# A change to a kernel

A Trainium2 kernel in Tile for eight cores. Each change is traced through the code before it is run; then its result is given, and at the end why.

## The inputs

From the reference program:

~~~python
kernel_name = 'mk_decoder_preln_d1_seqx_r4_664bbf'
~~~

The reference program's inputs, by name, type and shape, before any split over the cores:

~~~text
x: bfloat16 [32, 128, 1024]
ctx_4096: bfloat16 [32, 128, 1024]
L0_attn_attn_qkvw: bfloat16 [1024, 3072]
L0_attn_attn_qkvb: bfloat16 [3072]
L0_attn_attn_ow: bfloat16 [1024, 1024]
L0_attn_attn_ob: bfloat16 [1024]
L0_ffn_weight: bfloat16 [1024, 1024]
L0_ffn_bias: bfloat16 [1024]
~~~

## The kernel

This version passes the check below. Lines that stand in the diff are not repeated here, as marked.

~~~python
import math
import concourse.bass as bass
import concourse.tile as tile
from concourse import mybir
from concourse.kernels.custom_comms.mesh import tile_mesh_allgather_device
from concourse.masks import make_identity
# ... lines 7 to 20 stand in the diff
    x, cx = ins["x"], ins["ctx_4096"]
    qkvw, qkvb = ins["L0_attn_attn_qkvw"], ins["L0_attn_attn_qkvb"]
    ow, ob = ins["L0_attn_attn_ow"], ins["L0_attn_attn_ob"]
    fw, fb = ins["L0_ffn_weight"], ins["L0_ffn_bias"]
# ... lines 25 to 264 stand in the diff
~~~

## The check

Each version is built for the chip and then run in the instruction-level simulator with its race detector on. The run must end, and the outputs must be finite and agree with the reference within bounds. A version can fail by a data race, a semaphore race, a deadlock, NaN or inf, wrong values, a read of memory that it has not written, or a refusal by the build. The simulator fills memory that was never written with NaN and refuses most reads of bytes that still belong to an earlier tile. Tile gives a tile its slot at its first write; tiles of one tag take their slots in the order in which the code first writes them, while other ready work may be reordered; a deadlock over slots is found when the kernel is built.

## Change 1, to the kernel above

~~~diff
--- before.py
+++ after.py
@@ -7,14 +7,129 @@
 BF = mybir.dt.bfloat16
 F32 = mybir.dt.float32
 I16 = mybir.dt.int16
+I32 = mybir.dt.int32
 AF = mybir.ActivationFunctionType
 OP = mybir.AluOpType
 AX = mybir.AxisListType
 NB = 4
 MAGIC = 12582912.0
+SEED_S = 16.0 ** (-1.0 / 9.0)
+SEED = float(0x5F3759DF) + math.log2(SEED_S) * 2.0 ** 23
 def input_shard_spec():
     sh = (("core_a", "core_b", "hbm"), None, None)
     return {"x": sh, "ctx_4096": sh}
+class H:
+    def __init__(self, pool, shape, dt, name, tag=None, bufs=None):
+        self.pool, self.shape, self.dt, self.name, self.tag, self.bufs = pool, shape, dt, name, tag, bufs
+        self.ap = None
+        self.users = []
+        self.writers, self.readers = [], []
+    def __call__(self):
+        if self.ap is None:
+            kw = dict(tag=self.tag, bufs=self.bufs) if self.tag else {}
+            self.ap = self.pool.tile(self.shape, self.dt, name=self.name, **kw)
+        return self.ap
+class Op:
+    pass
+class Plan:
+    HOP = 130.0
+    def __init__(self):
+        self.ops = []
+    def add(self, eng, cost, fn, r=(), w=(), bias=0.0, after=()):
+        o = Op()
+        o.eng, o.cost, o.fn, o.bias = eng, cost, fn, bias
+        deps = list(after)
+        for h in r:
+            deps += h.writers
+            h.readers.append(o)
+        for h in w:
+            deps += h.writers + h.readers
+            if h in r:
+                deps = [d for d in deps if d is not o]
+            h.writers, h.readers = [o], []
+        o.deps = [d for d in dict.fromkeys(deps) if d is not o]
+        o.tiles = [h for h in dict.fromkeys([*r, *w]) if h.tag]
+        for h in o.tiles:
+            h.users.append(o)
+        o.idx = len(self.ops)
+        self.ops.append(o)
+        return o
+    def schedule(self):
+        succ = {o: [] for o in self.ops}
+        for o in self.ops:
+            for d in o.deps:
+                succ[d].append(o)
+        for o in reversed(self.ops):
+            o.level = o.cost + max((s.level + self.HOP for s in succ[o]), default=0.0)
+        for o in self.ops:
+            o.prio = o.level + o.bias
+            o.left = len(o.deps)
+            o.ready = 0.0
+        slots, held, pending = {}, {}, {}
+        for o in self.ops:
+            for h in o.tiles:
+                slots.setdefault(h.tag, [0.0] * h.bufs)
+                pending[h] = len(h.users)
+        free = {}
+        avail = {}
+        for o in self.ops:
+            avail.setdefault(o.eng, [])
+            free.setdefault(o.eng, 0.0)
+            if not o.left:
+                avail[o.eng].append(o)
+        order = []
+        while len(order) < len(self.ops):
+            best = None
+            for e, lst in avail.items():
+                for o in lst:
+                    t = max(free[e], o.ready)
+                    need = {}
+                    for h in o.tiles:
+                        if h not in held:
+                            need[h.tag] = need.get(h.tag, 0) + 1
+                    for tag, n in need.items():
+                        s = sorted(slots[tag])
+                        if len(s) < n:
+                            t = None
+                            break
+                        t = max(t, s[n - 1])
+                    if t is None:
+                        continue
+                    key = (t, -o.prio)
+                    if best is None or key < best[0]:
+                        best = (key, o, t)
+            assert best is not None, "no operation can run"
+            _, o, t = best
+            avail[o.eng].remove(o)
+            for h in o.tiles:
+                if h not in held:
+                    slots[h.tag].remove(min(slots[h.tag]))
+                    held[h] = True
+            end = t + o.cost
+            o.start, o.end = t, end
+            free[o.eng] = end
+            order.append(o)
+            for h in o.tiles:
+                pending[h] -= 1
+                h.last = max(getattr(h, "last", 0.0), end)
+                if not pending[h]:
+                    slots[h.tag].append(h.last + self.HOP)
+            for s in succ[o]:
+                s.left -= 1
+                hop = self.HOP if s.eng != o.eng or o.eng != "PE" else 0.0
+                s.ready = max(s.ready, end + hop)
+                if not s.left:
+                    avail[s.eng].append(s)
+        order.sort(key=lambda o: (o.start, o.idx))
+        return order
+def dve(n, mode=1, ptr=0):
+    return n / mode / 0.96 + 68 + 62 * ptr
+def act(n, ptr=0):
+    return n / 1.2 + 52 + 93 * ptr
+def pool(n, cyc=1.0):
+    return n * cyc / 1.2 + 220
+def pe(n, cols):
+    return n * (cols / 1.95 + 2.5)
 def kernel(tc, ins, outs):
     nc = tc.nc
     out = outs[0]
@@ -25,240 +140,282 @@
     wv = qkvw.rearrange("(ko p) n -> p ko n", p=128)
     owv = ow.rearrange("(ko p) n -> p ko n", p=128)
     outv = out.rearrange("(r b) p f -> b p r f", b=NB)
+    P = Plan()
+    add = P.add
     with tc.tile_pool(name="sb", bufs=1) as sb, tc.tile_pool(name="ps", bufs=1, space=bass.MemoryType.PSUM) as ps:
-        qp_cm = tc.tile_pool(name="qp", bufs=1)
-        qp = qp_cm.__enter__()
-        def psum_mm():
-            return ps.tile([128, 512], F32, name="mm", tag="mm", bufs=2)
-        def psum_sc():
-            return ps.tile([128, 4, 128], F32, name="sc", tag="sc", bufs=4)
-        def psum_tp():
-            return ps.tile([128, 8, 128], BF, name="tp", tag="tp", bufs=2)
-        xs = [sb.tile([128, 1024], BF, name=f"x{b}") for b in range(NB)]
+        def MM():
+            return H(ps, [128, 512], F32, "mm", "mm", 6)
+        def TP():
+            return H(ps, [128, 8, 128], BF, "tp", "tp", 2)
+        def S(shape, dt, name, tag=None, bufs=None):
+            return H(sb, shape, dt, name, tag, bufs)
+        def load(dst, src, kb, name):
+            return add("SP", max(kb * 1024 / 330.0, 600.0), lambda: nc.sync.dma_start(out=dst()[:], in_=src), w=[dst], bias=1e6)
+        xs = [S([128, 1024], BF, f"xin{b}") for b in range(NB)]
+        wq = [[S([128, 8, 256], BF, "wq", "big", 12) for i in range(2)] for j in range(6)]
+        cs = [S([128, 1024], BF, f"c{b}") for b in range(NB)]
+        owt = [S([128, 8, 512], BF, f"owt{h}") for h in range(2)]
+        wns = [S([128, 1024], BF, "wn", "wn", 3) for o in range(8)]
+        qb16, bvb, obb, fbb = S([16, 128], BF, "qb16"), S([128, 1024], BF, "bvb"), S([128, 1024], BF, "obb"), S([128, 1024], BF, "fbb")
+        def load_w(j):
+            for i in range(2):
+                c = 512 * j + 256 * i
+                load(wq[j][i], wv[:, :, c:c + 256], 512, "w")
+        load(xs[0], x[0, :, :], 256, "x")
+        load_w(4)
+        load(bvb, qkvb[2048:3072].partition_broadcast(128), 256, "b")
+        load(xs[1], x[1, :, :], 256, "x")
+        load(xs[2], x[2, :, :], 256, "x")
+        load(xs[3], x[3, :, :], 256, "x")
+        load_w(5)
+        load(qb16, qkvb[0:2048].rearrange("(j p) -> j p", p=128), 4, "b")
+        load_w(0)
+        load_w(2)
+        load_w(1)
+        load_w(3)
         for b in range(NB):
-            nc.sync.dma_start(out=xs[b][:], in_=x[b, :, :])
-        wq = [qp.tile([128, 8, 512], BF, name=f"wq{j}") for j in range(6)]
-        qb16 = sb.tile([16, 128], BF, name="qb16")
-        nc.scalar.dma_start(out=qb16[:], in_=qkvb[0:2048].rearrange("(j p) -> j p", p=128))
-        bvb = sb.tile([128, 1024], BF, name="bvb")
-        nc.scalar.dma_start(out=bvb[:], in_=qkvb[2048:3072].partition_broadcast(128))
-        for j in (4, 5, 0, 2, 1, 3):
-            nc.sync.dma_start(out=wq[j][:], in_=wv[:, :, 512 * j:512 * j + 512])
-        obb = sb.tile([128, 1024], BF, name="obb")
-        nc.scalar.dma_start(out=obb[:], in_=ob[:].partition_broadcast(128))
-        fbb = sb.tile([128, 1024], BF, name="fbb")
-        nc.scalar.dma_start(out=fbb[:], in_=fb[:].partition_broadcast(128))
-        cs = [sb.tile([128, 1024], BF, name=f"c{b}") for b in range(NB)]
+            load(cs[b], cx[b, :, :], 256, "c")
+        load(obb, ob[:].partition_broadcast(128), 256, "b")
+        for h in range(2):
+            load(owt[h], owv[:, :, 512 * h:512 * h + 512], 1024, "ow")
+        load(fbb, fb[:].partition_broadcast(128), 256, "b")
+        for o in range(8):
+            load(wns[o], fw[128 * o:128 * o + 128, :], 256, "fw")
+        ident = S([128, 128], BF, "ident")
+        add("Pool", 500, lambda: make_identity(nc, ident()[:]), w=[ident], bias=1e6)
+        col4, sel = S([128, 32], F32, "col4"), S([128, 4, 128], BF, "sel")
+        add("DVE", dve(128), lambda: nc.vector.tensor_reduce(out=col4()[:], in_=ident()[:].rearrange("p (g c) -> p c g", g=4), axis=AX.X, op=OP.add), r=[ident], w=[col4])
+        add("DVE", dve(512), lambda: nc.vector.tensor_copy(out=sel()[:], in_=col4()[:, 0:4].unsqueeze(2).to_broadcast([128, 4, 128])), r=[col4], w=[sel])
+        bqk = S([128, 16], F32, "bqk")
+        tb = TP()
+        add("PE", 100, lambda: nc.tensor.transpose(tb()[:, 0, 0:16], qb16()[:], ident()[0:16, 0:16]), r=[qb16, ident], w=[tb])
+        add("DVE", dve(16), lambda: nc.vector.tensor_copy(out=bqk()[:], in_=tb()[:, 0, 0:16]), r=[tb], w=[bqk])
+        nms = [S([128, 4, 32], BF, f"nm{i}") for i in range(4)]
+        for t in nms:
+            add("Pool", 200, lambda t=t: nc.gpsimd.memset(t()[:], 0.0), w=[t], bias=1e5)
+        vs = [S([128, 32, 33], BF, f"v{b}") for b in range(NB)]
+        for t in vs:
+            add("Pool", 150, lambda t=t: nc.gpsimd.memset(t()[:, :, 32:33], 1.0), w=[t], bias=1e5)
+        def rsqrt(mv, bias):
+            ve, y0, w0, y1, w1, rs = [S([128, 1], I32 if n == "y0" else F32, n, n, 4) for n in ("ve", "y0", "w0", "y1", "w1", "rs")]
+            def fn():
+                s2, s6 = SEED_S ** 2, SEED_S ** 6
+                y = y0()[:].bitcast(F32)
+                nc.vector.tensor_scalar(out=ve()[:], in0=mv()[:, 1:2], scalar1=1e-5, scalar2=None, op0=OP.add)
+                nc.vector.tensor_scalar(out=y0()[:], in0=ve()[:].bitcast(I32), scalar1=-0.5, scalar2=SEED, op0=OP.mult, op1=OP.add)
+                nc.vector.scalar_tensor_tensor(out=w0()[:], in0=y, scalar=ve()[:], in1=y, op0=OP.mult, op1=OP.mult)
+                nc.vector.scalar_tensor_tensor(out=y1()[:], in0=w0()[:], scalar=-3.0 * s2, in1=y, op0=OP.add, op1=OP.mult)
+                nc.vector.scalar_tensor_tensor(out=w1()[:], in0=y1()[:], scalar=ve()[:], in1=y1()[:], op0=OP.mult, op1=OP.mult)
+                nc.vector.scalar_tensor_tensor(out=rs()[:], in0=w1()[:], scalar=-12.0 * s6, in1=y1()[:], op0=OP.add, op1=OP.mult)
+            add("DVE", 1250, fn, r=[mv], w=[ve, y0, w0, y1, w1, rs], bias=bias)
+            return rs
+        def ln(xin, bias):
+            st, mv = S([128, 2, 6], F32, "st", "st", 4), S([128, 2], F32, "mv", "mv", 4)
+            def f():
+                for i in range(2):
+                    nc.vector.bn_stats(out=st()[:, i, :], in_=xin()[:, 512 * i:512 * i + 512])
+                nc.vector.bn_aggr(out=mv()[:], in_=st()[:])
+            add("DVE", 1500, f, r=[xin], w=[st, mv], bias=bias)
+            return mv, rsqrt(mv, bias)
+        def transpose8(src, bias):
+            t = TP()
+            def f():
+                for k in range(8):
+                    nc.tensor.transpose(t()[:, k, :], src()[:, 128 * k:128 * k + 128], ident()[:])
+            add("PE", pe(8, 128), f, r=[src, ident], w=[t], bias=bias)
+            return t
+        def BI(b):
+            return (NB - 1 - b) * 16000.0
+        xnTa = S([128, 8, 512], BF, "xnTa")
+        xnTs = [H(None, None, None, f"xnTs{b}") for b in range(NB)]
         for b in range(NB):
-            nc.sync.dma_start(out=cs[b][:], in_=cx[b, :, :])
-        owt = sb.tile([128, 8, 1024], BF, name="owt")
-        nc.sync.dma_start(out=owt[:], in_=owv)
-        ident = sb.tile([128, 128], BF, name="ident")
-        make_identity(nc, ident[:])
-        epst = sb.tile([128, 1], F32, name="epst")
-        nc.vector.memset(epst[:], 1e-5)
-        col4 = sb.tile([128, 32], F32, name="col4")
-        nc.vector.tensor_reduce(out=col4[:], in_=ident[:].rearrange("p (g c) -> p c g", g=4), axis=AX.X, op=OP.add)
-        sel = sb.tile([128, 4, 128], BF, name="sel")
-        nc.vector.tensor_copy(out=sel[:], in_=col4[:, 0:4].unsqueeze(2).to_broadcast([128, 4, 128]))
-        tb = psum_tp()
-        nc.tensor.transpose(tb[:, 0, 0:16], qb16[:], ident[0:16, 0:16])
-        bqk = sb.tile([128, 16], F32, name="bqk")
-        nc.vector.tensor_copy(out=bqk[:], in_=tb[:, 0, 0:16])
-        nms = []
-        for i in range(4):
-            t = sb.tile([128, 4, 32], BF, name=f"nm{i}")
-            nc.gpsimd.memset(t[:], 0.0)
-            nms.append(t)
-        vs = []
-        for b in range(NB):
-            t = sb.tile([128, 32, 33], BF, name=f"v{b}")
-            nc.gpsimd.memset(t[:, :, 32:33], 1.0)
-            vs.append(t)
-        def ln_stats(xin):
-            st = sb.tile([128, 2, 6], F32, name="st", tag="st", bufs=3)
-            for i in range(2):
-                nc.vector.bn_stats(out=st[:, i, :], in_=xin[:, 512 * i:512 * i + 512])
-            mv = sb.tile([128, 2], F32, name="mv", tag="mv", bufs=3)
-            nc.vector.bn_aggr(out=mv[:], in_=st[:])
-            lv = sb.tile([128, 1], F32, name="lv", tag="lv", bufs=3)
-            nc.scalar.activation(out=lv[:], in_=mv[:, 1:2], func=AF.Ln, bias=epst[:])
-            rs = sb.tile([128, 1], F32, name="rs", tag="rs", bufs=3)
-            nc.scalar.activation(out=rs[:], in_=lv[:], func=AF.Exp, scale=-0.5)
-            return mv, rs
-        def nbias(mv, rs):
-            nb = sb.tile([128, 1], F32, name="nb", tag="nb", bufs=3)
-            nc.vector.scalar_tensor_tensor(out=nb[:], in0=mv[:, 0:1], scalar=-1.0, in1=rs[:], op0=OP.mult, op1=OP.mult)
-            return nb
-        def transpose8(src):
-            t = psum_tp()
-            for k in range(8):
-                nc.tensor.transpose(t[:, k, :], src[:, 128 * k:128 * k + 128], ident[:])
-            return t
-        xnT = qp.tile([128, 8, 512], BF, name="xnT")
-        xobs = []
-        for b in range(NB):
-            mv, rs = ln_stats(xs[b])
-            xn = sb.tile([128, 1024], BF, name="xn", tag="xn", bufs=2)
-            nc.vector.tensor_scalar(out=xn[:], in0=xs[b][:], scalar1=mv[:, 0:1], scalar2=rs[:], op0=OP.subtract, op1=OP.mult)
-            t = transpose8(xn)
-            nc.scalar.copy(out=xnT[:, :, 128 * b:128 * b + 128], in_=t[:])
-        for b in range(NB):
-            for h in range(2):
-                p = psum_mm()
-                for k in range(8):
-                    nc.tensor.matmul(p[:], lhsT=xnT[:, k, 128 * b:128 * b + 128], rhs=wq[4 + h][:, k, :], start=(k == 0), stop=(k == 7))
-                nc.vector.tensor_tensor(
-                    out=vs[b][:, 16 * h:16 * h + 16, 0:32],
-                    in0=p[:].rearrange("p (h d) -> p h d", d=32),
-                    in1=bvb[:, 512 * h:512 * h + 512].rearrange("p (h d) -> p h d", d=32), op=OP.add)
-        ctxs = [sb.tile([128, 1024], BF, name=f"ctx{b}") for b in range(NB)]
+            mv, rs = ln(xs[b], 1e5)
+            xn = S([128, 1024], BF, "xn", "mid", 10)
+            add("DVE", dve(1024, 4, 2), lambda b=b, xn=xn, mv=mv, rs=rs: nc.vector.tensor_scalar(out=xn()[:], in0=xs[b]()[:], scalar1=mv()[:, 0:1], scalar2=rs()[:], op0=OP.subtract, op1=OP.mult),
+                r=[xs[b], mv, rs], w=[xn], bias=1e5)
+            t = transpose8(xn, 1e5)
+            add("ACT", act(1024), lambda b=b, t=t: nc.scalar.copy(out=xnTa()[:, :, 128 * b:128 * b + 128], in_=t()[:]), r=[t], w=[xnTs[b]], bias=1e5)
+        for h in range(2):
+            for b in range(NB):
+                p = MM()
+                def f(b=b, h=h, p=p):
+                    for i in range(2):
+                        for k in range(8):
+                            nc.tensor.matmul(p()[:, 256 * i:256 * i + 256], lhsT=xnTa()[:, k, 128 * b:128 * b + 128], rhs=wq[4 + h][i]()[:, k, :], start=(k == 0), stop=(k == 7))
+                add("PE", pe(16, 256), f, r=[xnTs[b], *wq[4 + h]], w=[p], bias=5e4)
+                add("DVE", dve(512), lambda b=b, h=h, p=p: nc.vector.tensor_tensor(
+                    out=vs[b]()[:, 16 * h:16 * h + 16, 0:32], in0=p()[:].rearrange("p (h d) -> p h d", d=32),
+                    in1=bvb()[:, 512 * h:512 * h + 512].rearrange("p (h d) -> p h d", d=32), op=OP.add), r=[p, bvb], w=[vs[b]], bias=5e4)
+        ctxs = [S([128, 1024], BF, f"ctx{b}") for b in range(NB)]
         sc_scale = 1.0 / math.sqrt(32.0)
+        s_ops = {}
         def attention(b, half, QT, KT):
+            bias = BI(b)
             qs = slice(128 * b, 128 * b + 128)
             nm = nms[(2 * b + half) % 4]
-            ss = [psum_sc() for _ in range(4)]
-            for c in range(4):
-                for g in range(4):
-                    r = slice(32 * g, 32 * g + 32)
-                    nc.tensor.matmul(ss[g][:, c, :], lhsT=QT[r, c, qs], rhs=KT[r, c, qs], start=True, stop=True)
+            ss = [MM() for _ in range(4)]
+            def v4(p):
+                return p()[:].rearrange("p (c k) -> p c k", c=4)
+            def f_s():
+                for c in range(4):
+                    for g in range(4):
+                        r = slice(32 * g, 32 * g + 32)
+                        nc.tensor.matmul(v4(ss[g])[:, c, :], lhsT=QT[c]()[r, qs], rhs=KT[c]()[r, qs], start=True, stop=True)
+            s_ops[half, b] = add("PE", 600, f_s, r=[*QT, *KT], w=ss, bias=bias)
             for g in range(4):
-                nc.vector.tensor_reduce(out=nm[:, g, 0:4], in_=ss[g][:], axis=AX.X, op=OP.max, negate=True)
-            t = psum_tp()
-            nc.tensor.transpose(t[:, 0, :], nm[:].rearrange("p g c -> p (g c)"), ident[:])
-            nmT = sb.tile([128, 128], BF, name="nmT", tag="nmT", bufs=2)
-            nc.vector.tensor_copy(out=nmT[:], in_=t[:, 0, :])
-            ts = [psum_sc() for _ in range(4)]
-            for c in range(4):
-                for g in range(4):
-                    r = slice(32 * g, 32 * g + 32)
-                    nc.tensor.matmul(ts[g][:, c, :], lhsT=KT[r, c, qs], rhs=QT[r, c, qs], start=True, stop=False)
-                for g in range(4):
-                    r = slice(32 * g, 32 * g + 32)
-                    nc.tensor.matmul(ts[g][:, c, :], lhsT=sel[r, c, :], rhs=nmT[r, :], start=False, stop=True)
-            pts = []
+                add("DVE", dve(512), lambda g=g: nc.vector.tensor_reduce(out=nm()[:, g, 0:4], in_=v4(ss[g]), axis=AX.X, op=OP.max, negate=True), r=[ss[g]], w=[nm], bias=bias)
+            t = TP()
+            add("PE", 170, lambda: nc.tensor.transpose(t()[:, 0, :], nm()[:].rearrange("p g c -> p (g c)"), ident()[:]), r=[nm, ident], w=[t], bias=bias)
+            nmT = S([128, 128], BF, "nmT", "nmT", 3)
+            add("DVE", dve(128, 2), lambda: nc.vector.tensor_copy(out=nmT()[:], in_=t()[:, 0, :]), r=[t], w=[nmT], bias=bias)
+            ts = [MM() for _ in range(4)]
+            def f_t():
+                for c in range(4):
+                    for g in range(4):
+                        r = slice(32 * g, 32 * g + 32)
+                        nc.tensor.matmul(v4(ts[g])[:, c, :], lhsT=KT[c]()[r, qs], rhs=QT[c]()[r, qs], start=True, stop=False)
+                    for g in range(4):
+                        r = slice(32 * g, 32 * g + 32)
+                        nc.tensor.matmul(v4(ts[g])[:, c, :], lhsT=sel()[r, c, :], rhs=nmT()[r, :], start=False, stop=True)
+            add("PE", 1100, f_t, r=[*QT, *KT, sel, nmT], w=ts, bias=bias)
+            pts = [S([128, 4, 128], BF, "pt", "pt", 12) for _ in range(4)]
             for g in range(4):
-                pt = sb.tile([128, 4, 128], BF, name="pt", tag="pt", bufs=12)
-                nc.scalar.activation(out=pt[:], in_=ts[g][:], func=AF.Exp, scale=sc_scale)
-                pts.append(pt)
-            cv = ctxs[b][:].rearrange("p (c g d) -> p g c d", g=4, d=32)
+                add("ACT", act(512), lambda g=g: nc.scalar.activation(out=pts[g]()[:], in_=v4(ts[g]), func=AF.Exp, scale=sc_scale), r=[ts[g]], w=[pts[g]], bias=bias)
             for gp in range(2):
-                a = ps.tile([128, 2, 4, 33], F32, name="av", tag="mm", bufs=2)
-                for gi in range(2):
-                    for c in range(4):
-                        g = 2 * gp + gi
-                        hd = 4 * (4 * half + c) + g
-                        nc.tensor.matmul(a[:, gi, c, :], lhsT=pts[g][:, c, :], rhs=vs[b][:, hd, :], start=True, stop=True)
-                rc = sb.tile([128, 2, 4, 1], F32, name="rc", tag="rc", bufs=4)
-                nc.vector.reciprocal(out=rc[:], in_=a[:, :, :, 32:33])
-                nc.vector.tensor_tensor(
-                    out=cv[:, 2 * gp:2 * gp + 2, 4 * half:4 * half + 4, :], in0=a[:, :, :, 0:32],
-                    in1=rc[:].to_broadcast([128, 2, 4, 32]), op=OP.mult)
+                a = H(ps, [128, 2, 4, 33], F32, "av", "tp", 2)
+                def f_av(gp=gp, a=a):
+                    for gi in range(2):
+                        for c in range(4):
+                            g = 2 * gp + gi
+                            nc.tensor.matmul(a()[:, gi, c, :], lhsT=pts[g]()[:, c, :], rhs=vs[b]()[:, 4 * (4 * half + c) + g, :], start=True, stop=True)
+                add("PE", 350, f_av, r=[pts[2 * gp], pts[2 * gp + 1], vs[b]], w=[a], bias=bias)
+                rc = S([128, 2, 4, 1], F32, "rc", "rc", 4)
+                def f_n(gp=gp, a=a, rc=rc):
+                    nc.vector.reciprocal(out=rc()[:], in_=a()[:, :, :, 32:33])
+                    cv = ctxs[b]()[:].rearrange("p (c g d) -> p g c d", g=4, d=32)
+                    nc.vector.tensor_tensor(out=cv[:, 2 * gp:2 * gp + 2, 4 * half:4 * half + 4, :], in0=a()[:, :, :, 0:32], in1=rc()[:].to_broadcast([128, 2, 4, 32]), op=OP.mult)
+                add("DVE", 550, f_n, r=[a], w=[rc, ctxs[b]], bias=bias)
         for half in range(2):
-            QT = qp.tile([128, 4, 512], BF, name="QT", tag="QT", bufs=2)
-            KT = qp.tile([128, 4, 512], BF, name="KT", tag="KT", bufs=2)
+            QT = [S([128, 512], BF, f"QT{half}{c}") for c in range(4)]
+            KT = [S([128, 512], BF, f"KT{half}{c}") for c in range(4)]
             for c in range(4):
                 for which, dst in ((0, QT), (1, KT)):
-                    p = psum_mm()
-                    for k in range(8):
-                        nc.tensor.matmul(p[:], lhsT=wq[2 * which + half][:, k, 128 * c:128 * c + 128], rhs=xnT[:, k, :], start=(k == 0), stop=(k == 7))
+                    p = MM()
+                    def f(c=c, which=which, p=p, half=half):
+                        for k in range(8):
+                            nc.tensor.matmul(p()[:], lhsT=wq[2 * which + half][c // 2]()[:, k, 128 * (c % 2):128 * (c % 2) + 128], rhs=xnTa()[:, k, :], start=(k == 0), stop=(k == 7))
+                    add("PE", pe(8, 512), f, r=[*xnTs, wq[2 * which + half][c // 2]], w=[p], bias=3e4 if half == 0 else 0)
                     j = 8 * which + 4 * half + c
-                    nc.scalar.activation(out=dst[:, c, :], in_=p[:], func=AF.Identity, bias=bqk[:, j:j + 1])
+                    add("ACT", act(512, 1), lambda p=p, j=j, d=dst[c]: nc.scalar.activation(out=d()[:], in_=p()[:], func=AF.Identity, bias=bqk()[:, j:j + 1]), r=[p, bqk], w=[dst[c]], bias=3e4 if half == 0 else 0)
             for b in range(NB):
                 attention(b, half, QT, KT)
-        qp_cm.__exit__(None, None, None)
-        lp_cm = tc.tile_pool(name="lp", bufs=1, reuse_waits="tile")
-        lp = lp_cm.__enter__()
-        cT = []
+        cT = [S([128, 8, 128], BF, f"cT{b}") for b in range(NB)]
         for b in range(NB):
-            t = transpose8(cs[b])
-            d = sb.tile([128, 8, 128], BF, name=f"cT{b}")
-            nc.scalar.copy(out=d[:], in_=t[:])
-            cT.append(d)
-        wT = sb.tile([128, 8, 1024], BF, name="wT")
+            t = transpose8(cs[b], 0)
+            add("ACT", act(1024), lambda b=b, t=t: nc.scalar.copy(out=cT[b]()[:], in_=t()[:]), r=[t], w=[cT[b]])
+        wT = S([128, 8, 1024], BF, "wT")
+        wTs = [H(None, None, None, f"wTs{o}") for o in range(8)]
         for o in range(8):
-            wn = sb.tile([128, 1024], BF, name="wn", tag="wn", bufs=2)
-            nc.sync.dma_start(out=wn[:], in_=fw[128 * o:128 * o + 128, :])
-            scb = sb.tile([128, 1], F32, name="scb", tag="scb", bufs=2)
-            nc.vector.tensor_reduce(out=scb[:], in_=wn[:], axis=AX.X, op=OP.max, apply_absolute_value=True)
-            q1 = sb.tile([128, 1], F32, name="q1", tag="q1", bufs=2)
-            nc.vector.tensor_scalar(out=q1[:], in0=scb[:], scalar1=1e-8, scalar2=1.0 / 127.0, op0=OP.max, op1=OP.mult)
-            nc.vector.reciprocal(out=q1[:], in_=q1[:])
-            q2 = sb.tile([128, 1], F32, name="q2", tag="q2", bufs=2)
-            nc.vector.tensor_scalar(out=q2[:], in0=scb[:], scalar1=1.0 / 127.0, scalar2=None, op0=OP.mult)
-            wf = sb.tile([128, 1024], F32, name="wf", tag="wf", bufs=1)
-            nc.gpsimd.tensor_scalar(out=wf[:], in0=wn[:], scalar1=q1[:], scalar2=MAGIC, op0=OP.mult, op1=OP.add)
-            wd = sb.tile([128, 1024], BF, name="wd", tag="wd", bufs=2)
-            nc.gpsimd.tensor_scalar(out=wd[:], in0=wf[:], scalar1=-MAGIC, scalar2=q2[:], op0=OP.add, op1=OP.mult)
-            t = transpose8(wd)
-            nc.scalar.copy(out=wT[:, :, 128 * o:128 * o + 128], in_=t[:])
+            wn = wns[o]
+            scb, q0, q1, q2 = [S([128, 1], F32, n, n, 3) for n in ("scb", "q0", "q1", "q2")]
+            wf, wd = S([128, 1024], F32, "wf", "big", 12), S([128, 1024], BF, "wd", "mid", 10)
+            def f(wn=wn, scb=scb, q0=q0, q1=q1, q2=q2):
+                nc.vector.tensor_reduce(out=scb()[:], in_=wn()[:], axis=AX.X, op=OP.max, apply_absolute_value=True)
+                nc.vector.tensor_scalar(out=q0()[:], in0=scb()[:], scalar1=1e-8, scalar2=1.0 / 127.0, op0=OP.max, op1=OP.mult)
+                nc.vector.reciprocal(out=q1()[:], in_=q0()[:])
+                nc.vector.tensor_scalar(out=q2()[:], in0=scb()[:], scalar1=1.0 / 127.0, scalar2=None, op0=OP.mult)
+            add("DVE", 1750, f, r=[wn], w=[scb, q0, q1, q2])
+            add("Pool", pool(1024), lambda wn=wn, wf=wf, q1=q1: nc.gpsimd.tensor_scalar(out=wf()[:], in0=wn()[:], scalar1=q1()[:], scalar2=MAGIC, op0=OP.mult, op1=OP.add), r=[wn, q1], w=[wf])
+            add("Pool", pool(1024), lambda wd=wd, wf=wf, q2=q2: nc.gpsimd.tensor_scalar(out=wd()[:], in0=wf()[:], scalar1=-MAGIC, scalar2=q2()[:], op0=OP.add, op1=OP.mult), r=[wf, q2], w=[wd])
+            t = transpose8(wd, 0)
+            add("ACT", act(1024), lambda o=o, t=t: nc.scalar.copy(out=wT()[:, :, 128 * o:128 * o + 128], in_=t()[:]), r=[t], w=[wTs[o]])
         xa_scale = 128 ** -0.5
-        for b in range(NB):
-            xob = lp.tile([128, 1024], F32, name="xob", tag="xob", bufs=1)
-            nc.gpsimd.tensor_tensor(out=xob[:], in0=xs[b][:], in1=obb[:], op=OP.add)
-            t = transpose8(ctxs[b])
-            aT = sb.tile([128, 8, 128], BF, name="aT", tag="aT", bufs=2)
-            nc.scalar.copy(out=aT[:], in_=t[:])
-            x1 = lp.tile([128, 1024], F32, name="x1", tag="x1", bufs=1)
+        def nbias(mv, rs, bias):
+            nb = S([128, 1], F32, "nb", "nb", 4)
+            add("DVE", 200, lambda: nc.vector.scalar_tensor_tensor(out=nb()[:], in0=mv()[:, 0:1], scalar=-1.0, in1=rs()[:], op0=OP.mult, op1=OP.mult), r=[mv, rs], w=[nb], bias=bias)
+            return nb
+        def post(b):
+            bias = BI(b)
+            xob = S([128, 1024], F32, "xob", "big", 12)
+            add("Pool", 2100, lambda: nc.gpsimd.tensor_tensor(out=xob()[:], in0=xs[b]()[:], in1=obb()[:], op=OP.add), r=[xs[b], obb], w=[xob], bias=bias, after=[s_ops[1, b]])
+            t = transpose8(ctxs[b], bias)
+            aT = S([128, 8, 128], BF, "aT", "mid", 10)
+            add("ACT", act(1024), lambda: nc.scalar.copy(out=aT()[:], in_=t()[:]), r=[t], w=[aT], bias=bias)
+            x1 = S([128, 1024], F32, "x1", "big", 12)
             for h in range(2):
                 hs = slice(512 * h, 512 * h + 512)
-                p = psum_mm()
+                p = MM()
+                def f(p=p, h=h):
+                    for k in range(8):
+                        nc.tensor.matmul(p()[:], lhsT=aT()[:, k, :], rhs=owt[h]()[:, k, :], start=(k == 0), stop=(k == 7))
+                add("PE", pe(8, 512), f, r=[aT, owt[h]], w=[p], bias=bias)
+                add("DVE", dve(512), lambda p=p, hs=hs: nc.vector.tensor_tensor(out=x1()[:, hs], in0=p()[:], in1=xob()[:, hs], op=OP.add), r=[p, xob], w=[x1], bias=bias)
+            mv, rs = ln(x1, bias)
+            nb = nbias(mv, rs, bias)
+            xn = S([128, 1024], BF, "xn", "mid", 10)
+            add("Pool", pool(1024), lambda: nc.gpsimd.tensor_scalar(out=xn()[:], in0=x1()[:], scalar1=rs()[:], scalar2=nb()[:], op0=OP.mult, op1=OP.add), r=[x1, rs, nb], w=[xn], bias=bias)
+            t2 = transpose8(xn, bias)
+            qT = S([128, 8, 128], BF, "qT", "mid", 10)
+            add("ACT", act(1024), lambda: nc.scalar.copy(out=qT()[:], in_=t2()[:]), r=[t2], w=[qT], bias=bias)
+            p2 = MM()
+            def f_sim():
                 for k in range(8):
-                    nc.tensor.matmul(p[:], lhsT=aT[:, k, :], rhs=owt[:, k, hs], start=(k == 0), stop=(k == 7))
-                nc.vector.tensor_tensor(out=x1[:, hs], in0=p[:], in1=xob[:, hs], op=OP.add)
-            mv, rs = ln_stats(x1)
-            nb = nbias(mv, rs)
-            xn = sb.tile([128, 1024], BF, name="xn", tag="xn", bufs=2)
-            nc.gpsimd.tensor_scalar(out=xn[:], in0=x1[:], scalar1=rs[:], scalar2=nb[:], op0=OP.mult, op1=OP.add)
-            t = transpose8(xn)
-            qT = sb.tile([128, 8, 128], BF, name="qT", tag="aT", bufs=2)
-            nc.scalar.copy(out=qT[:], in_=t[:])
-            p = psum_mm()
-            for k in range(8):
-                nc.tensor.matmul(p[:, 0:128], lhsT=qT[:, k, :], rhs=cT[b][:, k, :], start=(k == 0), stop=(k == 7))
-            nmx = sb.tile([128, 1], F32, name="nmx", tag="nmx", bufs=2)
-            nc.vector.tensor_reduce(out=nmx[:], in_=p[:, 0:128], axis=AX.X, op=OP.max, negate=True)
-            nc.vector.tensor_scalar(out=nmx[:], in0=nmx[:], scalar1=xa_scale, scalar2=None, op0=OP.mult)
-            ex = sb.tile([128, 128], F32, name="ex", tag="ex", bufs=2)
-            sm = sb.tile([128, 1], F32, name="sm", tag="sm", bufs=2)
-            nc.scalar.activation(out=ex[:], in_=p[:, 0:128], func=AF.Exp, bias=nmx[:], scale=xa_scale, accum_out=sm[:])
-            nc.vector.reciprocal(out=sm[:], in_=sm[:])
-            en = sb.tile([128, 128], BF, name="en", tag="en", bufs=2)
-            nc.vector.tensor_scalar(out=en[:], in0=ex[:], scalar1=sm[:], scalar2=None, op0=OP.mult)
-            x2 = lp.tile([128, 1024], F32, name=f"x2{b}")
+                    nc.tensor.matmul(p2()[:, 0:128], lhsT=qT()[:, k, :], rhs=cT[b]()[:, k, :], start=(k == 0), stop=(k == 7))
+            add("PE", pe(8, 128), f_sim, r=[qT, cT[b]], w=[p2], bias=bias)
+            nmx, nmy = S([128, 1], F32, "nmx", "nmx", 2), S([128, 1], F32, "nmy", "nmy", 2)
+            def f_mx():
+                nc.vector.tensor_reduce(out=nmx()[:], in_=p2()[:, 0:128], axis=AX.X, op=OP.max, negate=True)
+                nc.vector.tensor_scalar(out=nmy()[:], in0=nmx()[:], scalar1=xa_scale, scalar2=None, op0=OP.mult)
+            add("DVE", 450, f_mx, r=[p2], w=[nmx, nmy], bias=bias)
+            ex, sm, si = S([128, 128], F32, "ex", "ex", 2), S([128, 1], F32, "sm", "sm", 2), S([128, 1], F32, "si", "si", 2)
+            add("ACT", act(128, 2), lambda: nc.scalar.activation(out=ex()[:], in_=p2()[:, 0:128], func=AF.Exp, bias=nmy()[:], scale=xa_scale, accum_out=sm()[:]), r=[p2, nmy], w=[ex, sm], bias=bias)
+            en = S([128, 128], BF, "en", "en", 2)
+            def f_en():
+                nc.vector.reciprocal(out=si()[:], in_=sm()[:])
+                nc.vector.tensor_scalar(out=en()[:], in0=ex()[:], scalar1=si()[:], scalar2=None, op0=OP.mult)
+            add("DVE", 400, f_en, r=[ex, sm], w=[si, en], bias=bias)
+            x2 = S([128, 1024], F32, "x2", "big", 12)
             for h in range(2):
                 hs = slice(512 * h, 512 * h + 512)
-                p = psum_mm()
-                nc.tensor.matmul(p[:], lhsT=en[:], rhs=cs[b][:, hs], start=True, stop=True)
-                nc.vector.tensor_tensor(out=x2[:, hs], in0=p[:], in1=x1[:, hs], op=OP.add)
-            x2b = lp.tile([128, 1024], F32, name="x2b", tag="xob", bufs=1)
-            nc.gpsimd.tensor_tensor(out=x2b[:], in0=x2[:], in1=fbb[:], op=OP.add)
-            mv, rs = ln_stats(x2)
-            nb = nbias(mv, rs)
-            z = lp.tile([128, 1024], F32, name="z", tag="z", bufs=1)
-            nc.gpsimd.tensor_scalar(out=z[:], in0=x2[:], scalar1=rs[:], scalar2=nb[:], op0=OP.mult, op1=OP.add)
-            am = sb.tile([128, 1], F32, name="am", tag="am", bufs=2)
-            nc.vector.tensor_reduce(out=am[:], in_=z[:], axis=AX.X, op=OP.max, apply_absolute_value=True)
-            r1 = sb.tile([128, 1], F32, name="r1", tag="r1", bufs=2)
-            nc.vector.tensor_scalar(out=r1[:], in0=am[:], scalar1=1e-8, scalar2=1.0 / 127.0, op0=OP.max, op1=OP.mult)
-            r2 = sb.tile([128, 1], F32, name="r2", tag="r2", bufs=2)
-            nc.vector.reciprocal(out=r2[:], in_=r1[:])
-            zq = lp.tile([128, 1024], F32, name="zq", tag="zq", bufs=1)
-            nc.vector.tensor_scalar(out=zq[:], in0=z[:], scalar1=r2[:], scalar2=MAGIC, op0=OP.mult, op1=OP.add)
-            zl = zq[:].bitcast(BF).rearrange("p (n t) -> p n t", t=2)
-            t = psum_tp()
-            for k in range(8):
-                nc.tensor.transpose(t[:, k, :], zl[:, 128 * k:128 * k + 128, 0], ident[:])
-            zT = sb.tile([128, 8, 128], BF, name="zT", tag="aT", bufs=2)
-            nc.scalar.copy(out=zT[:], in_=t[:].bitcast(I16))
-            ot = lp.tile([128, 1024], BF, name="ot", tag="ot", bufs=2)
+                p = MM()
+                add("PE", pe(1, 512), lambda p=p, hs=hs: nc.tensor.matmul(p()[:], lhsT=en()[:], rhs=cs[b]()[:, hs], start=True, stop=True), r=[en, cs[b]], w=[p], bias=bias)
+                add("DVE", dve(512), lambda p=p, hs=hs: nc.vector.tensor_tensor(out=x2()[:, hs], in0=p()[:], in1=x1()[:, hs], op=OP.add), r=[p, x1], w=[x2], bias=bias)
+            x2b = S([128, 1024], F32, "x2b", "big", 12)
+            mv3, rs3 = ln(x2, bias)
+            nb3 = nbias(mv3, rs3, bias)
+            z = S([128, 1024], F32, "z", "big", 12)
+            add("Pool", pool(1024), lambda: nc.gpsimd.tensor_scalar(out=z()[:], in0=x2()[:], scalar1=rs3()[:], scalar2=nb3()[:], op0=OP.mult, op1=OP.add), r=[x2, rs3, nb3], w=[z], bias=bias)
+            add("Pool", 2100, lambda: nc.gpsimd.tensor_tensor(out=x2b()[:], in0=x2()[:], in1=fbb()[:], op=OP.add), r=[x2, fbb], w=[x2b], bias=bias)
+            am, r1, r2 = [S([128, 1], F32, n, n, 3) for n in ("am", "r1", "r2")]
+            zq = S([128, 1024], F32, "zq", "big", 12)
+            def f_q():
+                nc.vector.tensor_reduce(out=am()[:], in_=z()[:], axis=AX.X, op=OP.max, apply_absolute_value=True)
+                nc.vector.tensor_scalar(out=r1()[:], in0=am()[:], scalar1=1e-8, scalar2=1.0 / 127.0, op0=OP.max, op1=OP.mult)
+                nc.vector.reciprocal(out=r2()[:], in_=r1()[:])
+                nc.vector.tensor_scalar(out=zq()[:], in0=z()[:], scalar1=r2()[:], scalar2=MAGIC, op0=OP.mult, op1=OP.add)
+            add("DVE", 2300, f_q, r=[z], w=[am, r1, r2, zq], bias=bias)
+            t3 = TP()
+            def f_zt():
+                zl = zq()[:].bitcast(BF).rearrange("p (n t) -> p n t", t=2)
+                for k in range(8):
+                    nc.tensor.transpose(t3()[:, k, :], zl[:, 128 * k:128 * k + 128, 0], ident()[:])
+            add("PE", pe(8, 128), f_zt, r=[zq, ident], w=[t3], bias=bias)
+            zT = S([128, 8, 128], BF, "zT", "mid", 10)
+            add("ACT", act(1024), lambda: nc.scalar.copy(out=zT()[:], in_=t3()[:].bitcast(I16)), r=[t3], w=[zT], bias=bias)
             for h in range(2):
                 hs = slice(512 * h, 512 * h + 512)
-                p = psum_mm()
-                for k in range(8):
-                    nc.tensor.matmul(p[:], lhsT=zT[:, k, :], rhs=wT[:, k, hs], start=(k == 0), stop=(k == 7))
-                nc.vector.scalar_tensor_tensor(out=ot[:, hs], in0=p[:], scalar=r1[:], in1=x2b[:, hs], op0=OP.mult, op1=OP.add)
-            ev = lp.tile([128, 8, 1024], BF, name="ev", tag="ev", bufs=1)
-            tile_mesh_allgather_device(tc, ev[:], ot[:], "R p f -> S p R f", replica_groups=[list(range(8))])
-            nc.sync.dma_start(out=outv[b], in_=ev[:])
-        lp_cm.__exit__(None, None, None)
+                ot = S([128, 512], BF, "ot", "ot", 3)
+                p = MM()
+                def f_f(p=p, hs=hs):
+                    for k in range(8):
+                        nc.tensor.matmul(p()[:], lhsT=zT()[:, k, :], rhs=wT()[:, k, hs], start=(k == 0), stop=(k == 7))
+                add("PE", pe(8, 512), f_f, r=[zT, *wTs[4 * h:4 * h + 4]], w=[p], bias=bias)
+                add("DVE", dve(512, 1, 1), lambda p=p, hs=hs, ot=ot: nc.vector.scalar_tensor_tensor(out=ot()[:], in0=p()[:], scalar=r1()[:], in1=x2b()[:, hs], op0=OP.mult, op1=OP.add), r=[p, r1, x2b], w=[ot], bias=bias)
+                ev = S([128, 8, 512], BF, "ev", "ev", 1)
+                add("Pool", 800, lambda ev=ev, ot=ot: tile_mesh_allgather_device(tc, ev()[:], ot()[:], "R p f -> S p R f", replica_groups=[list(range(8))]), r=[ot], w=[ev], bias=bias)
+                add("SP", 4000, lambda ev=ev, hs=hs: nc.sync.dma_start(out=outv[b][:, :, hs], in_=ev()[:]), r=[ev], bias=bias)
+        for b in range(NB):
+            post(b)
+        with tc.manual_schedule():
+            for o in P.schedule():
+                o.fn()
~~~

### Trace

1. The diff, in order.
 - Constants: I32, SEED_S, SEED.
 - New classes `H` (lazy tile), `Op` and `Plan` (list scheduler), with cost functions.
 - Pools: `qp` and `lp` go. PSUM tags become "mm" with 6 slots and "tp" with 2; `av` moves to "tp".
 - Loads: all on SP. `wq` is split into 256-column halves under tag "big" (12 slots), which later holds wf, xob, x1, x2, x2b, z and zq.
 - LN: Ln/Exp gives way to a bit-seeded rsqrt on DVE.
 - `xnTa`, `wT`: written through tokens `xnTs`, `wTs`.
 - QT/KT: four tiles per half.
 - Output: `ot` and `ev` are halved to 512 columns, giving eight all-gathers.
 - Everything is emitted in `P.schedule()` order under `tc.manual_schedule()`.

2. PSUM space. "mm" is 512 fp32 = 2048 B, six banks. "tp" is 8·128·2 = 2048 B, two banks; `av` is 2·4·33·4 = 1056 B and fits one. The sum is 8 banks of 8.

3. SBUF space, in bytes per partition. xin 8192, big 49152, c 8192, owt 16384, wn 6144, biases 6144, qb16/ident/col4/sel/bqk 1728, nm 1024, v 8448, rsqrt/st/mv 1152, mid 20480, xnTa 8192, ctx 8192, nmT 768, pt 12288, rc 128, QT/KT 16384, cT 8192, wT 16384, small q and nb tiles 512, nmx to en 1792, am/r1/r2 288, ot 3072, ev 8192. The total is 211424. The Trainium skill gives 224 − 16 = about 208 KiB usable, so about 1,400 B remain. Any scratch inside the helpers is not printed.

4. Can the emission order deadlock over slots? `schedule` picks the smallest `t` each time, and a slot returns at `h.last + self.HOP` only when `pending[h]` is 0. So each taker is emitted after every user of the tile that freed its slot. wf drains into wd, wd into tp, tp into wT, which needs no slot; mm drains into DVE or ACT. "big" starts with 12 `wq` tiles; later each b needs at most about three of them (x2b, z, zq), 12 for four b. The order is topological, so no cycle appears.

5. PSUM groups. V writes columns 0–255 for k = 0..7, then 256–511. The second `start=True` clears bits of the bank, not data, and the first group is finished. In `f_t` each `ts[g]` is opened at c and closed by the `sel` matmul before c+1 opens it. Row tile g always writes its own tile `ss[g]` or `ts[g]`, hence its own bank. These close by the zero-region rule of the Trainium skill's PSUM page.

6. The rsqrt arithmetic. y0 ≈ S·r. w0 = S²; y1 = (S² − 3S²)·S·r = −2S³r; w1 = 4S⁶; rs = (4S⁶ − 12S⁶)(−2S³r) = 16·S⁹·r, with S⁹ = 1/16. The result is r. A seed about 5 % off leaves about 2e-5 after two Newton steps. The int32 seed goes through fp32, losing some low bits only. The operands are SBUF ones on DVE, legal.

7. Closures, since every emission is deferred. QK binds `c, which, p, half`; the activation binds `p, j, d`; wf/wd bind `wn, wf, q1` and `wd, wf, q2`; `attention` and `post` are functions with their own scopes, and `p`, `hs`, `ot`, `ev` are defaults there.
 The first LN loop reads: `lambda b=b, xn=xn, mv=mv: nc.vector.tensor_scalar(... scalar1=mv()[:, 0:1], scalar2=rs()[:] ...)`. `rs` is not among the defaults. It is a local of `kernel`, rebound by `mv, rs = ln(xs[b], 1e5)` on each trip. `nbias`, `post` and `rsqrt` have their own `rs`; none rebinds this one.

8. What does each lambda see? All are called from `o.fn()` after the loop, when `rs` is the handle of b=3. So xn0, xn1 and xn2 scale by the rstd of batch 3, row p, while subtracting their own mean. The passing version read its own `rs` inside the trip.

9. Is batch 3's `rs` written before xn0 reads it? The plan lists `r=[xs[b], mv, rs]` with the right handle, so xn0 depends only on rsqrt0, and the order must be run.
 - The four x loads have the longest chains and about equal levels, so SP takes them first: 794 ns each, ready at about 924, 1719, 2513, 3308.
 - DVE: col4 at 630–831; ln0 924–2424. At 2424 rsqrt0 is ready only at 2554, so ln1 goes, to 3924. Then ln2 and ln3 outrank rsqrt0, being one stage longer: to 6924.
 - rsqrt0 6924–8174, rsqrt1 to 9424. xn0 is ready, but rsqrt2 and rsqrt3 have a higher level: to 11924.
 - xn0 to xn2 follow, then xn3.
 So batch 3's `rs` is written before all four reads. Four slots of that tag hold four tiles, and no fifth appears until `post`. The unwritten-read suspicion closes; the dependency is tracked by Tile on the real tile.

10. The effect. For b = 0..2, `xn` is finite but multiplied by rs₃[p]/rs_b[p]. If rows are independent draws over 1024 features, that ratio departs from 1 by some 3 %. It enters V, Q and K for three of four batches, Q·K doubly. The residual `x` is untouched, so the output error is diluted. The bounds are not printed, so whether they catch it is not certain, but the values are wrong on every schedule with this order.

11. Remaining places. `nms[(2b+half) % 4]` is reused with writer/reader dependencies in add order. `vs` memset covers column 32, the adds 0–31. `f_f` for h reads `wTs[4h:4h+4]`, matching columns 512h. `ev` has one slot, freed by the SP store, and every core issues the same eight gathers in one order. The body of `manual_schedule` is not printed.

12. Weighing. Space is tight but fits; slots and PSUM close. The one fault found is the late-bound `rs`, which yields finite, wrongly normalised activations for batches 0 to 2. The forecast is wrong values, with real doubt because the error is a few percent on an attention branch added to a residual.

Verdict before the run: it gives wrong values (chance of passing: 38 in 100).

### Result

The version passed the check.

## Why change 1 passed

A near version was refused by the build:

~~~text
AssertionError: In a pool, same tags must have the same bufs, align_bytes and offset, but bufs 2 != 1 or align_bytes 32 != 32 or offset None != None for x1
~~~

From that version to this one (the hunks that bear on the fault; 8 others are left out):

~~~diff
--- before.py
+++ after.py
@@ -152,9 +152,9 @@
         def load(dst, src, kb, name):
             return add("SP", max(kb * 1024 / 330.0, 600.0), lambda: nc.sync.dma_start(out=dst()[:], in_=src), w=[dst], bias=1e6)
-        xs = [S([128, 1024], BF, f"x{b}") for b in range(NB)]
-        wq = [[S([128, 8, 256], BF, f"wq{j}_{i}") for i in range(2)] for j in range(6)]
+        xs = [S([128, 1024], BF, f"xin{b}") for b in range(NB)]
+        wq = [[S([128, 8, 256], BF, "wq", "big", 12) for i in range(2)] for j in range(6)]
         cs = [S([128, 1024], BF, f"c{b}") for b in range(NB)]
         owt = [S([128, 8, 512], BF, f"owt{h}") for h in range(2)]
-        wns = [S([128, 1024], BF, "wn", "wn", 4) for o in range(8)]
+        wns = [S([128, 1024], BF, "wn", "wn", 3) for o in range(8)]
         qb16, bvb, obb, fbb = S([16, 128], BF, "qb16"), S([128, 1024], BF, "bvb"), S([128, 1024], BF, "obb"), S([128, 1024], BF, "fbb")
         def load_w(j):
@@ -227,10 +227,9 @@
         def BI(b):
             return (NB - 1 - b) * 16000.0
-        xnT = [S([128, 8, 128], BF, f"xnT{b}") for b in range(NB)]
         xnTa = S([128, 8, 512], BF, "xnTa")
         xnTs = [H(None, None, None, f"xnTs{b}") for b in range(NB)]
         for b in range(NB):
             mv, rs = ln(xs[b], 1e5)
-            xn = S([128, 1024], BF, "xn", "xn", 3)
+            xn = S([128, 1024], BF, "xn", "mid", 10)
             add("DVE", dve(1024, 4, 2), lambda b=b, xn=xn, mv=mv, rs=rs: nc.vector.tensor_scalar(out=xn()[:], in0=xs[b]()[:], scalar1=mv()[:, 0:1], scalar2=rs()[:], op0=OP.subtract, op1=OP.mult),
                 r=[xs[b], mv, rs], w=[xn], bias=1e5)
@@ -337,10 +337,10 @@
         def post(b):
             bias = BI(b)
-            xob = S([128, 1024], F32, "xob", "xob", 2)
-            add("Pool", 2100, lambda: nc.gpsimd.tensor_tensor(out=xob()[:], in0=xs[b]()[:], in1=obb()[:], op=OP.add), r=[xs[b], obb], w=[xob], bias=bias)
+            xob = S([128, 1024], F32, "xob", "big", 12)
+            add("Pool", 2100, lambda: nc.gpsimd.tensor_tensor(out=xob()[:], in0=xs[b]()[:], in1=obb()[:], op=OP.add), r=[xs[b], obb], w=[xob], bias=bias, after=[s_ops[1, b]])
             t = transpose8(ctxs[b], bias)
-            aT = S([128, 8, 128], BF, "aT", "aT", 4)
+            aT = S([128, 8, 128], BF, "aT", "mid", 10)
             add("ACT", act(1024), lambda: nc.scalar.copy(out=aT()[:], in_=t()[:]), r=[t], w=[aT], bias=bias)
-            x1 = S([128, 1024], F32, "x1", "x1", 2)
+            x1 = S([128, 1024], F32, "x1", "big", 12)
             for h in range(2):
                 hs = slice(512 * h, 512 * h + 512)
@@ -375,5 +375,5 @@
                 nc.vector.tensor_scalar(out=en()[:], in0=ex()[:], scalar1=si()[:], scalar2=None, op0=OP.mult)
             add("DVE", 400, f_en, r=[ex, sm], w=[si, en], bias=bias)
-            x2 = S([128, 1024], F32, "x2", "x2", 2)
+            x2 = S([128, 1024], F32, "x2", "big", 12)
             for h in range(2):
                 hs = slice(512 * h, 512 * h + 512)
~~~

The easiest break is a tag collision in the single pool `sb`. `H.__call__` passes `tag` and `bufs` only `if self.tag else {}`, so an untagged tile takes its name as tag, with the pool's `bufs=1`. The message states the rule: within a pool, the same tag must have the same `bufs`.

The near version named the inputs `f"x{b}"`, so one was tag x1 with 1 buffer, while `post` asked for `S([128, 1024], F32, "x1", "x1", 2)`. That is the refusal "bufs 2 != 1 ... for x1". "x2" would have collided alike; the build stopped before showing it. Here the inputs are `f"xin{b}"`, and x1 and x2 use `"big", 12`. Either edit alone ends these two collisions. All "big" tiles say 12, "mid" 10, "wn" 3, and `av` matches `TP` with "tp" at 2.

The deferred closures hold too: the normalising lambda binds `mv=mv, rs=rs`, as the diff's unchanged context line prints, so every batch scales by its own rstd. Slot order is kept because `schedule` returns a slot only when `if not pending[h]`, after all users of the old tile have been chosen. The byte sum, 211424 of about 212,800, fits.

On a chip. No chip run of this version is shown, and a pass in the simulator leaves that open.

The trace in hindsight. Step 7 went wrong. It quoted the lambda's default list as ending in `mv=mv:` and said "`rs` is not among the defaults". The line prints `lambda b=b, xn=xn, mv=mv, rs=rs:`, so the handle is bound on each trip. Reading the default list to its colon would have closed the suspicion. Step 8 (batch 3's rstd for all), step 10 (an error of some 3 %) and the finding in step 12 fall with it; step 9's timing run answered a question that does not arise.

No step compared tags with default names and their `bufs`, the place where the near version broke. Merging "big" from many names and renaming the inputs to `xin{b}` called for that comparison.

Step 4's "about three" tiles per batch omits xob, x1 and x2. Its conclusion rests on the `pending` accounting and on `assert best is not None`, which would have stopped the build had no operation found a slot, not on that count. The sums in steps 2 and 3 and the algebra in step 6 recount correctly.

To carry over. When closures are deferred out of a loop, read each default list to its end before calling a name late-bound. When tiles of one pool are renamed or retagged, compare each explicit tag with the names of untagged tiles and check that their `bufs` agree.
